# A change to a kernel

A Trainium2 kernel in raw Bass. Each change is traced through the code before it is run; then its result is given, and at the end why.

## The inputs

From the reference program:

~~~python
kernel_name = 'mk_gnn_ffn_d2_gnn_r8_8d4dd6'
~~~

The reference program's inputs, by name, type and shape:

~~~text
x: float32 [6250, 256]
src: int32 [206250]
dst: int32 [206250]
edge_attr_3: float32 [206250, 3]
L0_gnn_W: float32 [256, 256]
L0_gnn_a_src: float32 [8, 32]
L0_gnn_a_dst: float32 [8, 32]
L0_gnn_edge_W: float32 [256, 3]
L0_gnn_edge_b: float32 [256]
L0_gnn_bias: float32 [256]
L0_ffn_Wr: float32 [256, 8]
L0_ffn_br: float32 [8]
L0_ffn_ln_g: float32 [8, 256]
L0_ffn_ln_b: float32 [8, 256]
L0_ffn_W1: float32 [8, 256, 1024]
L0_ffn_b1: float32 [8, 1024]
L0_ffn_W2: float32 [8, 1024, 256]
L0_ffn_b2: float32 [8, 256]
L1_gnn_W: float32 [256, 256]
L1_gnn_attn_l: float32 [1, 8, 32]
L1_gnn_attn_r: float32 [1, 8, 32]
L1_gnn_bias: float32 [256]
L1_ffn_gate_w: float32 [256, 8]
L1_ffn_gate_b: float32 [8]
L1_ffn_w1: float32 [8, 256, 1024]
L1_ffn_b1: float32 [8, 1024]
L1_ffn_w2: float32 [8, 1024, 256]
L1_ffn_b2: float32 [8, 256]
~~~

## The kernel

This version passes the check below. Parts that the changes do not touch are left out, as marked.

~~~python
from contextlib import ExitStack
import numpy as np
import concourse.bass as bass
from concourse import mybir
F32 = mybir.dt.float32
BF16 = mybir.dt.bfloat16
I32 = mybir.dt.int32
ALU = mybir.AluOpType
ACT = mybir.ActivationFunctionType
AX_X = mybir.AxisListType.X
P = 128
N, D, E = 6250, 256, 206250
HEADS, DH = 8, 32
NT = -(-N // P)
NP = NT * P
EC = -(-E // P)
E_LAST = E - (P - 1) * EC
WIN = P // HEADS
STEP = 484
NI = -(-E // STEP)
IT = -(-NI // P)
MAXW = NI + -(-N // WIN)
WT = -(-(MAXW + 1) // P)
RB = 256
NR = P * EC // RB
CH = 4
CK = P
BE = CH * CK
# ... lines 29 to 38 stand in the diff
FLOOR = -1.0e20
EPS = 1e-5
ROW = D + HEADS
PAIRS = 9
K_ENC = PAIRS * 4
def semaphores(nc, ctx, prefix):
# ... lines 45 to 48 left out
    def sem(name):
        taken.append(nc.alloc_semaphore(prefix + name))
        return taken[-1]
    ctx.callback(retire)
    return sem
def hold(eng, sem, value, passed):
    eng.wait_ge(sem, value)
    eng.sem_inc(passed, 1)
def plan_phase(nc, io, dr):
    with ExitStack() as ctx:
        sb = lambda n, s, d: ctx.enter_context(nc.sbuf_tensor("pl_" + n, s, d))
        ps = lambda n, s: ctx.enter_context(nc.psum_tensor("pl_" + n, s, F32))
        sem = semaphores(nc, ctx, "pl_")
        dst_i = sb("dst_i", [P, EC], I32)
        src_i = sb("src_i", [P, EC], I32)
        dst_f = sb("dst_f", [P, EC], F32)
        pmax = sb("pmax", [P, EC], F32)
        smin = sb("smin", [P, EC], F32)
        attr = sb("attr", [P, EC, 3], F32)
# ... lines 68 to 75 stand in the diff
        allone = sb("allone", [P, P], F32)
        ends = sb("ends", [P, 4], F32)
        erow = sb("erow", [1, 4, P + 1], F32)
# ... lines 79 to 99 left out
        bwi = sb("bwi", [P, 2], I32)
        wi = sb("wi", [P, 1], I32)
        winb = sb("winb", [P, 3], F32)
        nbf = sb("nbf", [1, 4], F32)
        nbi = sb("nbi", [1, 4], I32)
        pt = ps("pt", [P, 512])
        pb = ps("pb", [P, 1024])
        pc = ps("pc", [P, 512])
# ... lines 108 to 114 stand in the diff
        s_wg = [sem(f"wg{k}") for k in range(4)]
        full = NI // P
        block = ctx.enter_context(nc.Block())
        @block.gpsimd
        def _(pool):
            nc.gpsimd.memset(ident[:, :], 0.0).then_inc(s_const, 1)
# ... lines 121 to 151 left out
            with pool.Fori(0, tiles) as u:
                hold(pool, s_bt, u * 2 + 1, s_go)
                pool.indirect_dma_start(winb[:, :], None, dr["win"][:, :],
                                        bass.IndirectOffsetOnAxis(wi[:, 0:1], 0)).then_inc(s_wq, 16)
        @block.sync
        def _(sp):
            sp.wait_ge(s_pad, 1)
            v = io["dst"]
            sp.dma_start(dst_i[0:P - 1, :], v[0:(P - 1) * EC].rearrange("(p e) -> p e", p=P - 1)).then_inc(s_in, 16)
            sp.dma_start(dst_i[P - 1:P, 0:E_LAST], v[(P - 1) * EC:E].rearrange("(p e) -> p e", p=1)).then_inc(s_in, 16)
            sp.wait_ge(s_pad, 3)
            v = io["edge_attr_3"]
            sp.dma_start(attr[0:P - 1, :, :], v[0:(P - 1) * EC, :].rearrange("(p e) c -> p e c", p=P - 1)).then_inc(s_attr, 16)
            sp.dma_start(attr[P - 1:P, 0:E_LAST, :], v[(P - 1) * EC:E, :].rearrange("(p e) c -> p e c", p=1)).then_inc(s_attr, 16)
# ... lines 166 to 176 stand in the diff
                    left = dr["pmax"][(full * P + s) * STEP:E:STEP]
                    sp.dma_start(vg[0:left.shape[0], s, full:full + 1], left.rearrange("(p e) -> p e", e=1)).then_inc(s_grid, 16)
                for s, name in ((0, "pmax"), (1, "smin")):
# ... lines 180 to 202 stand in the diff
                act.wait_ge(s_rest, i)
                nc.scalar.copy(part[:, i, :, :], rest[:, :, :]).then_inc(s_split, 1)
            act.wait_ge(s_pad, 7)
            act.wait_ge(s_split, 3)
            for i in range(3):
                for c in range(3):
                    act.dma_start(dr["attrp"][4 * i + c, 0:P * EC].rearrange("(p e) -> p e", p=P), part[:, i, c, :]).then_inc(s_tab, 16)
                act.dma_start(dr["attrp"][4 * i + 3, 0:P * EC].rearrange("(p e) -> p e", p=P),
                              ones[:, 0 if i == 0 else 1, :]).then_inc(s_tab, 16)
            act.dma_start(dr["attrp"][:, P * EC:EP], tail_b[:, :]).then_inc(s_tab, 16)
        @block.tensor
        def _(pe):
# ... lines 215 to 222 left out
            for s in range(2):
                for c in range(0, NR, 512):
                    mm = nc.tensor.matmul(pn[:, s, c:min(c + 512, NR)], allone[0:1, :], brow[0:1, s, c:min(c + 512, NR)],
# ... lines 226 to 230 left out
            for r in range(2):
                for t in range(IT):
                    mm = nc.tensor.matmul(pb[:, r * 512 + t * P:r * 512 + (t + 1) * P], iv[:, r, t:t + 1].to_broadcast([P, P]), ident[:, :],
# ... lines 234 to 236 left out
            for t in range(IT):
                mm = nc.tensor.matmul(pc[:, t * P:(t + 1) * P], iv[:, 2, t:t + 1].to_broadcast([P, P]), ident[:, :], start=True, stop=True)
# ... lines 239 to 243 left out
            for t in range(WT):
                mm = nc.tensor.matmul(pb[:, t * P:(t + 1) * P], cum[:, t:t + 1].to_broadcast([P, P]), ident[:, :],
# ... lines 246 to 248 left out
        def _(v):
            steps = [0]
            def done(ins):
                steps[0] += 1
                ins.then_inc(s_chain, 1)
                v.wait_ge(s_chain, steps[0])
# ... lines 255 to 262 left out
            nc.vector.memset(dst_i[:, :], PAD_DST).then_inc(s_pad, 1)
            nc.vector.memset(src_i[:, :], 0).then_inc(s_pad, 1)
            nc.vector.memset(attr[:, :, :], 0.0).then_inc(s_pad, 1)
            nc.vector.memset(tail_i[:, :], 0).then_inc(s_pad, 1)
            nc.vector.memset(tail_b[:, :], 0.0).then_inc(s_pad, 1)
# ... lines 268 to 273 stand in the diff
            done(nc.vector.tensor_tensor_scan(pmax[:, :], dst_f[:, :], dst_f[:, :], -1.0, ALU.max, ALU.max))
            done(nc.vector.tensor_tensor_scan(smin[:, ::-1], dst_f[:, ::-1], dst_f[:, ::-1], float(PAD_DST), ALU.min, ALU.min))
            done(nc.vector.tensor_copy(ends[:, 0:1], pmax[:, EC - 1:EC]))
# ... lines 277 to 378 left out
def node_phase(nc, io, dr, layer):
    first = layer == 0
    with ExitStack() as ctx:
        sb = lambda n, s, d: ctx.enter_context(nc.sbuf_tensor(f"n{layer}_" + n, s, d))
        ps = lambda n, s: ctx.enter_context(nc.psum_tensor(f"n{layer}_" + n, s, F32))
        sem = semaphores(nc, ctx, f"n{layer}_")
        U = 7
# ... lines 386 to 395 left out
        amask = sb("amask", [P, 2, HEADS], F32)
        amat = sb("amat", [P, 2, 2 * HEADS], F32)
        ident = sb("ident", [P, P], F32)
        ncol = sb("ncol", [P, NT], F32)
# ... lines 400 to 406 stand in the diff
        ps_h = ps("ps_h", [P, 2, 512])
        ps_t = ps("ps_t", [P, 2, 512])
        ps_a = ps("ps_a", [P, 2, 512])
        s_x = [sem(f"x{c}") for c in range(U)]
        s_w, s_const, s_zero, s_stat, s_var, s_std, s_xn, s_chain = (sem(n) for n in ("w", "const", "zero", "stat", "var", "std", "xn", "chain"))
        s_wt, s_wts, s_amat, s_xt, s_xts, s_h, s_hts, s_hrow, s_a, s_acp, s_pass, s_passp, s_xg, s_pa = (
            sem(n) for n in ("wt", "wts", "amat", "xt", "xts", "h", "hts", "hrow", "a", "acp", "pass", "passp", "xg", "pa"))
        s_st = [sem(f"st{k}") for k in range(U)]
        a_names = ("L0_gnn_a_src", "L0_gnn_a_dst") if first else ("L1_gnn_attn_l", "L1_gnn_attn_r")
        n_st = 16 * (3 if first else 2)
        slot = lambda k: k % 2
# ... lines 418 to 420 left out
        def _(sp):
# ... lines 422 to 426 left out
            for c in range(U):
                if first and c == U - 1:
# ... lines 429 to 431 left out
                    sp.dma_start(xs[0:N - (NT - 1) * P, NT - 1, :], io["x"][(NT - 1) * P:N, :]).then_inc(s_x[c], 16)
# ... lines 433 to 436 left out
            for k in range(U):
                sp.sem_inc(s_st[k], 16)
            with sp.Fori(0, NT // U) as i:
                for k in range(U):
                    hold(sp, s_hrow, i * U + (k + 3), s_pass)
                    hold(sp, s_acp, i * U + (k + 3), s_pass)
                    n0 = i * (U * P) + k * P
                    sp.dma_start(dr["table"][bass.ds(n0, P), :], row[:, k, :]).then_inc(s_st[k], 16)
# ... lines 445 to 451 stand in the diff
        def _(pool):
            nc.gpsimd.memset(ident[:, :], 0.0).then_inc(s_const, 1)
            nc.gpsimd.memset(amask[:, :, :], 1.0).then_inc(s_const, 1)
            pool.wait_ge(s_const, 2)
            nc.gpsimd.affine_select(out=ident[:, :], in_=ident[:, :], compare_op=ALU.not_equal, fill=1.0, base=0,
                                    pattern=[[-1, P]], channel_multiplier=1).then_inc(s_const, 1)
            nc.gpsimd.affine_select(out=amask[:, :, :], in_=amask[:, :, :], compare_op=ALU.is_ge, fill=0.0, base=0,
                                    pattern=[[P, 2], [-DH, HEADS]], channel_multiplier=1).then_inc(s_const, 1)
            pool.wait_ge(s_const, 4)
            nc.gpsimd.affine_select(out=amask[:, :, :], in_=amask[:, :, :], compare_op=ALU.is_ge, fill=0.0, base=DH - 1,
                                    pattern=[[-P, 2], [DH, HEADS]], channel_multiplier=-1).then_inc(s_const, 1)
# ... lines 463 to 465 left out
        def _(pe):
            pe.wait_ge(s_const, 6)
            pe.wait_ge(s_w, 48)
            if first:
                for o in range(2):
                    for i in range(2):
                        mm = nc.tensor.transpose(ps_x[:, i, o * P:(o + 1) * P], w_in[:, o, i * P:(i + 1) * P], ident[:, :])
# ... lines 473 to 475 left out
            def turn(i, k):
                hold(pe, s_xg, i * U + (k + 1), s_passp)
                hold(pe, s_xts, left(i, k), s_passp)
                for c in range(2):
                    mm = nc.tensor.transpose(ps_x[:, slot(k), c * P:(c + 1) * P], xg[:, k, c * P:(c + 1) * P], ident[:, :])
                mm.then_inc(s_xt, 1)
            def project(i, k):
# ... lines 483 to 485 left out
                for c in range(2):
                    nc.tensor.matmul(ps_h[:, slot(k), 0:D], xt[:, k, c, :], w[:, c, :], start=(c == 0), stop=(c == 1))
                for o in range(2):
                    for c in range(2):
                        mm = nc.tensor.matmul(ps_t[:, slot(k), o * P:(o + 1) * P], w[:, c, o * P:(o + 1) * P], xt[:, k, c, :],
                                              start=(c == 0), stop=(c == 1))
                mm.then_inc(s_h, 1)
            def logits(i, k):
# ... lines 494 to 500 stand in the diff
                turn(i, 1)
                for k in range(U):
# ... lines 503 to 509 left out
        def _(act):
            if first:
                act.wait_ge(s_wt, 1)
                nc.scalar.copy(w[:, :, :], ps_x[:, 0:2, 0:D]).then_inc(s_wts, 1)
# ... lines 514 to 536 left out
        def _(v):
            steps = [0]
# ... lines 539 to 562 left out
            v.sem_inc(s_var, 1)
            v.wait_ge(s_std, 1)
            done(nc.vector.reciprocal(rstd[:, :], std[:, :]))
            v.sem_inc(s_hts, 2)
            v.sem_inc(s_acp, 2)
            def normalise(i, k):
                t = i * U + k
                nc.vector.tensor_scalar(xg[:, k, :], xs[:, bass.ds(t, 1), :], mean[:, bass.ds(t, 1)], rstd[:, bass.ds(t, 1)],
                                        ALU.subtract, ALU.mult).then_inc(s_xg, 1)
# ... lines 572 to 578 stand in the diff
                nc.vector.tensor_copy(wcol[:, k, :, 1], ps_a[:, slot(k), HEADS:2 * HEADS])
                nc.vector.tensor_copy(row[:, k, D:ROW], ps_a[:, slot(k), 0:HEADS]).then_inc(s_acp, 1)
            with v.Fori(0, NT // U) as i:
# ... lines 582 to 588 left out
def edge_phase(nc, io, dr, layer):
    first = layer == 0
    with ExitStack() as ctx:
        sb = lambda n, s, d: ctx.enter_context(nc.sbuf_tensor(f"e{layer}_" + n, s, d))
        ps = lambda n, s: ctx.enter_context(nc.psum_tensor(f"e{layer}_" + n, s, F32))
        sem = semaphores(nc, ctx, f"e{layer}_")
        ident = sb("ident", [P, P], F32)
        hmask = sb("hmask", [P, 2, HEADS], F32)
        own_i = sb("own_i", [P, HEADS], I32)
        prow_i = sb("prow_i", [P, 1], I32)
        own = sb("own", [P, HEADS], F32)
# ... lines 600 to 608 stand in the diff
        encr = sb("encr", [P, 2, 2, BE], F32)
        bd = sb("bd", [P, 2, 2, P], F32)
        mask = sb("mask", [P, 2, BE], F32)
        x = sb("x", [P, BE], F32)
        z = sb("z", [P, BE], F32)
        lk = sb("lk", [P, 2, BE], F32)
        prob = sb("prob", [P, 2, BE], F32)
        pt = sb("pt", [P, 2, CH * P], F32)
        mx = sb("mx", [P, 4], F32)
        nmo = sb("nmo", [P, UN], F32)
        negm = sb("negm", [P, UN], F32)
        corr = sb("corr", [P, UN], F32)
        denb = sb("denb", [P, UN], F32)
        den = sb("den", [P, 3], F32)
        dia = sb("dia", [P, HEADS, DH], F32)
        dg = sb("dg", [P, DH], F32)
# ... lines 625 to 631 stand in the diff
        w_enc = sb("w_enc", [K_ENC, D], BF16)
        ps_e = ps("ps_e", [P, 2, 512])
        ps_s = ps("ps_s", [P, 2, 512])
        ps_t = ps("ps_t", [P, 2, 512])
        ps_o = ps("ps_o", [P, 2, 512])
        s_nb, s_const, s_w, s_wp, s_we, s_init = (sem(n) for n in ("nb", "const", "w", "wp", "we", "init"))
        s_load = [sem(f"load{k}") for k in range(UN)]
# ... lines 639 to 647 stand in the diff
            return eng.value_load(nbi[0:1, 0:1], min_val=1, max_val=MAXS)
        block = ctx.enter_context(nc.Block())
        @block.sync
        def _(sp):
            sp.dma_start(nbi[0:1, :], dr["nblk"][:, :]).then_inc(s_nb, 16)
            if first:
                with nc.allow_non_contiguous_dma(reason="a 256 x 3 matrix transposed, once"):
                    sp.dma_start(w_st[0:3, :], io["L0_gnn_edge_W"].rearrange("o c -> c o")).then_inc(s_w, 16)
                sp.dma_start(w_st[3:4, :], io["L0_gnn_edge_b"].rearrange("(a o) -> a o", a=1)).then_inc(s_w, 16)
                sp.wait_ge(s_wp, 1)
# ... lines 658 to 701 stand in the diff
            nc.gpsimd.memset(ident[:, :], 0.0).then_inc(s_const, 1)
            nc.gpsimd.memset(hmask[:, :, :], 1.0).then_inc(s_const, 1)
            pool.wait_ge(s_const, 2)
            nc.gpsimd.affine_select(out=ident[:, :], in_=ident[:, :], compare_op=ALU.not_equal, fill=1.0, base=0,
                                    pattern=[[-1, P]], channel_multiplier=1).then_inc(s_const, 1)
            nc.gpsimd.affine_select(out=hmask[:, :, :], in_=hmask[:, :, :], compare_op=ALU.is_ge, fill=0.0, base=0,
                                    pattern=[[P, 2], [-DH, HEADS]], channel_multiplier=1).then_inc(s_const, 1)
            pool.wait_ge(s_const, 4)
            nc.gpsimd.affine_select(out=hmask[:, :, :], in_=hmask[:, :, :], compare_op=ALU.is_ge, fill=0.0, base=DH - 1,
                                    pattern=[[-P, 2], [DH, HEADS]], channel_multiplier=-1).then_inc(s_const, 1)
# ... lines 712 to 726 stand in the diff
                    hold(pool, s_o, i * UN + (k + 2), s_pg)
                    gather(k, i + 1)
            for k in range(UN):
                hold(pool, s_rows[k], steps * (16 * CH) + 16 * CH, s_pg)
        @block.tensor
        def _(pe):
# ... lines 733 to 735 left out
            pe.sem_inc(s_o, 1)
# ... lines 737 to 742 left out
            def score(b, p):
# ... lines 744 to 751 left out
                for j in range(CH):
                    mm = nc.tensor.matmul(ps_s[:, p, j * CK:(j + 1) * CK], arep[0:CK, p, j, :, :].rearrange("p t h -> p (t h)"),
                                          ident[0:CK, 0:CK], start=not first, stop=True, skip_group_check=True)
                mm.then_inc(s_s, 1)
            def turn(b, p):
                hold(pe, s_exp, b + 1, s_pp)
                hold(pe, s_pt, b + 1, s_pp)
# ... lines 759 to 767 stand in the diff
                mm.then_inc(s_o, 1)
            def encs(b):
# ... lines 770 to 775 stand in the diff
            score(1, 1)
            encs(2)
            turn(0, 0)
            if not first:
                total(0, 0, 0)
            steps = steps_of(pe)
            with pe.Fori(0, steps) as i:
                for q in range(UN):
                    score(i * UN + (q + 2), q % 2)
                    if first:
# ... lines 786 to 792 stand in the diff
            if first:
                total(steps * UN, 0, 0)
            turn(steps * UN + 1, 1)
            total(steps * UN + 1, 1, 1)
        @block.scalar
        def _(act):
            act.sem_inc(s_relu, 1)
            act.sem_inc(s_pt, 1)
            def relu(b, p, half):
# ... lines 802 to 804 left out
                nc.scalar.activation(encr[:, p, half, :], ps_e[:, half, :], ACT.Relu).then_inc(s_relu, 1)
# ... lines 806 to 834 left out
            steps = steps_of(act)
# ... lines 836 to 846 left out
        def _(v):
# ... lines 848 to 858 left out
            if first:
# ... lines 860 to 862 left out
                nc.vector.tensor_tensor(w_rest[:, :], w_st[:, :], w_part[:, 0, :], ALU.subtract).then_inc(s_init, 1)
                v.wait_ge(s_init, 9)
                nc.vector.tensor_copy(w_part[:, 1, :], w_rest[:, :]).then_inc(s_init, 1)
                v.wait_ge(s_init, 10)
                nc.vector.tensor_tensor(w_rest[:, :], w_rest[:, :], w_part[:, 1, :], ALU.subtract).then_inc(s_init, 1)
                v.wait_ge(s_init, 11)
# ... lines 869 to 879 stand in the diff
            def counted(base):
                n = [0]
                def did(ins):
                    ins.then_inc(s_v, 1)
                    n[0] += 1
                    return base + n[0]
                return n, did
# ... lines 887 to 900 left out
            def sums_c(c_pos, k, did):
                need(c_pos)
                did(nc.vector.reciprocal(den[:, 2:3], den[:, 1:2]))
                return did(nc.vector.scalar_tensor_tensor(acc[:, :], acc[:, :], corr[:, k:k + 1], dg[:, :], ALU.mult, ALU.add))
            def sums_d(b, c_acc, k):
                need(c_acc)
                hold(v, s_out, b * 16 + 16, s_pv)
                nc.vector.tensor_scalar(res[:, k, :], acc[:, :], den[:, 2:3], None, ALU.mult).then_inc(s_fin, 1)
# ... lines 909 to 915 stand in the diff
                if inside:
                    c_den = sums_a(b - 2, p, kf, did)
                did(masks(kn, turns if k + 1 < UN else turns + 1, 1 - p))
                if inside:
                    c_pos = sums_b(c_den, did)
                else:
                    need(base)
                hold(v, s_s, b + 1, s_pv)
                nc.vector.tensor_tensor_reduce(
                    out=x[:, :], in0=ps_s[:, p, :], in1=mask[:, p, :], scale=1.0, scalar=3.0 * MASKED,
                    op0=ALU.add, op1=ALU.max, accum_out=mx[:, 0:1]).then_inc(s_a, 1)
                if inside:
                    c_acc = sums_c(c_pos, kf, did)
                if behind:
                    diagonal(kn, turns if k + 1 < UN else turns + 1, 1 - p)
                hold(v, s_a, b + 2, s_pv)
# ... lines 932 to 938 stand in the diff
                need(c_z)
                did(nc.vector.scalar_tensor_tensor(lk[:, p, :], x[:, :], wc[:, k, 1:2], z[:, :], ALU.add, ALU.max))
                need(c_lm)
# ... lines 942 to 951 stand in the diff
                diagonal(2, 0, 0)
            step(1, 1, 0, 1, 1 + SCO, False)
            steps = steps_of(v)
            before = 1 + 2 * SCO
# ... lines 956 to 962 stand in the diff
SUB = TB // P
EXP, FF = 8, 1024
FC = FF // P
DC = D // P
CAP = -(-(5 * N) // (4 * EXP))
# ... lines 968 to 971 left out
def ffn_phases(nc, io, dr, layer, src, out):
    first = layer == 0
# ... lines 974 to 981 left out
    with ExitStack() as outer:
# ... lines 983 to 988 left out
        with ExitStack() as ctx:
            sb = lambda n, s, d: ctx.enter_context(nc.sbuf_tensor(f"r{layer}_" + n, s, d))
            ps = lambda n, s: ctx.enter_context(nc.psum_tensor(f"r{layer}_" + n, s, F32))
            sem = semaphores(nc, ctx, f"r{layer}_")
# ... lines 993 to 998 left out
            ident = sb("ident", [P, P], F32)
# ... lines 1000 to 1026 left out
            s_w, s_const, s_zero, s_fill, s_sum, s_chain, s_stat, s_var, s_std, s_agu, s_xtn = (
                sem(n) for n in ("w", "const", "zero", "fill", "sum", "chain", "stat", "var", "std", "agu", "xtn"))
            s_xg, s_t, s_xT, s_l, s_lg, s_pick, s_cnt, s_slot, s_sc, s_pp, s_pa, s_pv, s_soft, s_exp, s_in = (
# ... lines 1030 to 1033 left out
            def _(sp):
                sp.wait_ge(s_zero, 2)
                for c in range(R):
                    rest = N - (NT - 1) * P
# ... lines 1038 to 1083 left out
            def _(pe):
                pe.wait_ge(s_const, 8)
                pe.wait_ge(s_w, 48)
                def turn(i, k):
                    hold(pe, s_xg, i * R + (k + 1), s_pp)
                    hold(pe, s_xT, i * R + (k + 1), s_pp)
                    for c in range(DC):
                        mm = nc.tensor.transpose(ps_x[:, pslot(k), c * P:(c + 1) * P], xg[:, k, c * P:(c + 1) * P], ident[:, :])
                    mm.then_inc(s_t, 1)
                def logits(i, k):
                    hold(pe, s_xT, i * R + (k + 3), s_pp)
                    for c in range(DC):
                        mm = nc.tensor.matmul(ps_l[:, bass.ds(i * R + k, 1), :], xT[:, k, c, :], wr[:, c, :], start=(c == 0), stop=(c == DC - 1))
# ... lines 1097 to 1123 left out
            def _(v):
                steps = [0]
# ... lines 1126 to 1139 left out
                for c in range(R):
                    v.wait_ge(s_x[c], 32 if first and c == R - 1 else 16)
                    v.wait_ge(s_ag[c % 2], 16 * (c // 2 + 1))
                    rows = xs[:, c * R:(c + 1) * R, :]
# ... lines 1144 to 1256 left out
        with ExitStack() as ctx:
            sb = lambda n, s, d: ctx.enter_context(nc.sbuf_tensor(f"x{layer}_" + n, s, d))
            ps = lambda n, s: ctx.enter_context(nc.psum_tensor(f"x{layer}_" + n, s, F32))
            sem = semaphores(nc, ctx, f"x{layer}_")
            ident = sb("ident", [P, P], F32)
# ... lines 1262 to 1269 left out
            hT = sb("hT", [P, 2, FC, TB], F32)
# ... lines 1271 to 1274 left out
            s_const, s_t, s_xT, s_h, s_act, s_y, s_yc, s_pp, s_pa, s_pv, s_ps = (
# ... lines 1276 to 1283 left out
            def _(sp):
                def load(b, k):
                    e = sp.value_load(tab_i[0:1, bass.ds(b, 1)], min_val=0, max_val=EXP - 1)
                    one = lambda name: io[name][bass.ds(e, 1)]
                    sp.dma_start(xin[:, k, :, :], xb[bass.ds(b * TB, TB), :].rearrange("(s p) d -> p s d", p=P)).then_inc(s_ldx[k], 16)
                    if first:
                        sp.dma_start(lng[:, k, :], one("L0_ffn_ln_g").rearrange("a (p c) -> (a p) c", c=DC)).then_inc(s_ldx[k], 16)
                        sp.dma_start(lnb[:, k, :], one("L0_ffn_ln_b").rearrange("a (p c) -> (a p) c", c=DC)).then_inc(s_ldx[k], 16)
                    sp.dma_start(w1[:, k, :, :], one(names["w1"]).rearrange("a (p c) f -> (a p) c f", c=DC)).then_inc(s_ldw[k], 16)
                    sp.dma_start(w2[:, k, :, :], one(names["w2"]).rearrange("a (p j) d -> (a p) j d", j=FC)).then_inc(s_ldw[k], 16)
                    sp.dma_start(b1[:, k, :], one(names["b1"]).rearrange("a (p j) -> (a p) j", j=FC)).then_inc(s_ldw[k], 16)
                    sp.dma_start(b2[:, k, :], one(names["b2"]).rearrange("a d -> (a d)").partition_broadcast(P)).then_inc(s_ldw[k], 16)
# ... lines 1296 to 1316 left out
            def _(pe):
                pe.wait_ge(s_const, 2)
                def turn(k):
                    for c in range(DC):
                        for s in range(SUB):
                            mm = nc.tensor.transpose(ps_x[:, c, s * P:(s + 1) * P],
# ... lines 1323 to 1327 left out
                with pe.Fori(0, pairs) as i:
                    for k in range(2):
                        hold(pe, s_ldw[k], i * n_ldw + n_ldw, s_pp)
                        hold(pe, s_xT, i * 2 + (k + 1), s_pp)
                        for j in range(FC):
                            hold(pe, s_act, i * (2 * FC) + (k * FC + j + 1), s_pp)
                            for c in range(DC):
                                mm = nc.tensor.matmul(ps_h[:, j % 4, 0:TB],
# ... lines 1336 to 1341 left out
                        for j in range(FC):
                            hold(pe, s_act, i * (2 * FC) + (k * FC + j + 5), s_pp)
                            for s in range(SUB):
                                mm = nc.tensor.matmul(ps_y[:, s, 0:D], hT[:, k, j, s * P:(s + 1) * P], w2[:, k, j, :],
# ... lines 1346 to 1358 left out
            def _(v):
# ... lines 1360 to 1371 left out
                with v.Fori(0, pairs) as i:
                    for k in range(2):
# ... lines 1374 to 1377 left out
                        for s in range(SUB):
                            ins = nc.vector.tensor_tensor(y[:, k, s, :], ps_y[:, s, 0:D], b2[:, k, :], ALU.add)
                        ins.then_inc(s_yc, 1)
        with ExitStack() as ctx:
            sb = lambda n, s, d: ctx.enter_context(nc.sbuf_tensor(f"c{layer}_" + n, s, d))
            sem = semaphores(nc, ctx, f"c{layer}_")
# ... lines 1384 to 1388 left out
            s_one, s_res, s_out, s_pv, s_ps, s_z, s_fl = (sem(n) for n in ("one", "res", "out", "pv", "ps", "z", "fl"))
# ... lines 1390 to 1399 left out
            def _(v):
# ... lines 1401 to 1403 left out
                with v.Fori(0, NT // R) as i:
                    for k in range(R):
                        t = i * R + k
                        row = xs[:, bass.ds(t, 1), :]
# ... lines 1408 to 1417 left out
                    if not first:
# ... lines 1419 to 1427 left out
                        rows = xs[:, bass.ds(i * R, R), :]
                        nc.vector.tensor_tensor(rows, rows, part[:, :, :], ALU.add).then_inc(s_res, R)
                        hold(v, s_res, i * R + R, s_pv)
            @block.sync
            def _(sp):
                rest = N - (NT - 1) * P
# ... lines 1434 to 1438 left out
                if not first:
                    sp.dma_start(out[(NT - 1) * P:N, :], xs[0:rest, NT - 1, :]).then_inc(s_out, 16)
                sp.wait_ge(s_out, 16 * R + (0 if first else 16))
# ... lines 1442 to 1450 stand in the diff
    return dr
def build(nc, io, out):
    dr = scratch(nc)
# ... lines 1454 to 1464 left out
def kernel(**inputs):
# ... lines 1466 to 1469 left out
    for name in _INS:
        a = np.ascontiguousarray(inputs[name])
        arrays[f"in_{name}_dram"] = a
        io[name] = nc.dram_tensor(f"in_{name}_dram", a.shape, mybir.dt.from_np(a.dtype), kind="ExternalInput").ap()
# ... lines 1474 to 1477 left out
~~~

## The check

Each version is built for the chip and then run in the instruction-level simulator with its race detector on. The run must end, and the outputs must be finite and agree with the reference within bounds. A version can fail by a data race, a semaphore race, a deadlock, NaN or inf, wrong values, a read of memory that it has not written, or a refusal by the build. The simulator fills memory that was never written with NaN and refuses most reads of bytes that still belong to an earlier tile.

## Change 1, to the kernel above

~~~diff
--- before.py
+++ after.py
@@ -29,10 +29,10 @@
 UN = 6
 TAIL = BE * (UN + 10)
 EP = P * EC + TAIL
-MAXB = MAXW * (-(-E // BE)) + P * 2
-MAXB = -(-MAXB // P) * P
 LAG = 2
-TAB = 2 * UN + LAG
+AHEAD = 2
+HALF_UN = UN // 2
+MAXB = -(-(MAXW + E // BE + 4 * UN) // P) * P
 PARTS = 12
 PAD_DST = 100000
 MASKED = -1.0e30
@@ -68,8 +68,10 @@
         rest = sb("rest", [P, 3, EC], F32)
         part = sb("part", [P, 3, 3, EC], BF16)
         ones = sb("ones", [P, 2, EC], BF16)
-        tail_i = sb("tail_i", [2, TAIL], I32)
+        tail_i = sb("tail_i", [P, TAIL // P], I32)
+        tail_f = sb("tail_f", [P, TAIL // P], F32)
         tail_b = sb("tail_b", [PARTS, TAIL], BF16)
+        src_f = sb("src_f", [P, EC], F32)
         zpad = sb("zpad", [NP - N, D], F32)
         ident = sb("ident", [P, P], F32)
         upper = sb("upper", [P, P], F32)
@@ -108,7 +110,7 @@
         pn = ps("pn", [P, 2, 1024])
         s_in, s_attr, s_pad, s_const, s_pe, s_tab = (sem(n) for n in ("in", "attr", "pad", "const", "pe", "tab"))
         s_out, s_row, s_wq, s_bt, s_rix, s_zp = (sem(n) for n in ("out", "row", "wq", "bt", "rix", "zp"))
-        s_pass, s_split, s_rest, s_bl, s_grid = (sem(n) for n in ("pass", "split", "rest", "bl", "grid"))
+        s_pass, s_split, s_rest, s_bl, s_grid, s_srcf, s_fill = (sem(n) for n in ("pass", "split", "rest", "bl", "grid", "srcf", "fill"))
         s_win, s_go, s_cp, s_step, s_chain, s_tile = (sem(n) for n in ("win", "go", "cp", "step", "chain", "tile"))
         s_ends, s_scan, s_final, s_iv, s_cumi, s_nb, s_cum, s_blk = (
             sem(n) for n in ("ends", "scan", "final", "iv", "cumi", "nb", "cum", "blk"))
@@ -166,11 +168,15 @@
             v = io["src"]
             sp.dma_start(src_i[0:P - 1, :], v[0:(P - 1) * EC].rearrange("(p e) -> p e", p=P - 1)).then_inc(s_bl, 16)
             sp.dma_start(src_i[P - 1:P, 0:E_LAST], v[(P - 1) * EC:E].rearrange("(p e) -> p e", p=1)).then_inc(s_bl, 16)
+            sp.wait_ge(s_pad, 7)
+            sp.wait_ge(s_zp, 3)
+            sp.dma_start(dr["blk"].rearrange("(p r) c -> p (r c)", p=P), tail_i[:, 0:(MAXB + P) * 4 // P]).then_inc(s_fill, 16)
+            sp.dma_start(dr["blkf"].rearrange("(p r) c -> p (r c)", p=P), tail_f[:, 0:MAXB // P]).then_inc(s_fill, 16)
             sp.wait_ge(s_final, 1)
             sp.dma_start(dr["pmax"].rearrange("(p e) -> p e", p=P), pmax[:, :]).then_inc(s_out, 16)
             sp.dma_start(dr["smin"].rearrange("(p e) -> p e", p=P), smin[:, :]).then_inc(s_out, 16)
             sp.wait_ge(s_out, 32)
-            sp.wait_ge(s_zp, 2)
+            sp.wait_ge(s_zp, 3)
             with nc.allow_non_contiguous_dma(reason="every STEP-th and every RB-th word of a sorted list, once"):
                 for s in range(2):
                     sp.dma_start(vg[:, s, 0:full], dr["pmax"][s * STEP:s * STEP + full * P * STEP:STEP].rearrange("(t p) -> p t", p=P)).then_inc(s_grid, 16)
@@ -180,23 +186,31 @@
                     sp.dma_start(brow[0:1, s, :], dr[name][RB - 1:P * EC:RB].rearrange("(a r) -> a r", a=1)).then_inc(s_grid, 16)
             sp.wait_ge(s_in, 32)
             sp.wait_ge(s_bl, 32)
-            for tile, name, r in ((dst_i, "dstp", 0), (src_i, "srcp", 1)):
+            sp.wait_ge(s_srcf, 1)
+            for tile, tail, name in ((dst_i, tail_i, "dstp"), (src_f, tail_f, "srcf")):
                 sp.dma_start(dr[name][0:P * EC].rearrange("(p e) -> p e", p=P), tile[:, :]).then_inc(s_tab, 16)
-                sp.dma_start(dr[name][P * EC:EP].rearrange("(p e) -> p e", p=1), tail_i[0:1, :]).then_inc(s_tab, 16)
+                sp.dma_start(dr[name][P * EC:EP].rearrange("(p e) -> p e", p=P), tail[:, :]).then_inc(s_tab, 16)
             sp.dma_start(dr["agg"][N:NP, :], zpad[:, :]).then_inc(s_tab, 16)
             sp.wait_ge(s_step, 1)
             sp.dma_start(dr["win"].rearrange("(t p) c -> p t c", p=P), win[:, :, :]).then_inc(s_win, 16)
             sp.dma_start(dr["nblk"][:, :], nbi[0:1, :]).then_inc(s_tab, 16)
+            sp.wait_ge(s_fill, 32)
             tiles = sp.value_load(nbi[0:1, 1:2], min_val=1, max_val=MAXB // P)
             with sp.Fori(0, tiles) as u:
                 hold(sp, s_bt, u * 2 + 2, s_pass)
-                sp.dma_start(dr["blk"][bass.ds(u * P, P), :], bwi[:, :]).then_inc(s_row, 16)
+                sp.dma_start(dr["blk"][bass.ds(u * P + AHEAD, P), 0:2], bwi[:, :]).then_inc(s_row, 16)
+                with nc.allow_non_contiguous_dma(reason="a column of the table of blocks"):
+                    sp.dma_start(dr["blk"][bass.ds(u * P + (AHEAD + UN + LAG), P), 2:3], bwi[:, 0:1]).then_inc(s_row, 16)
+                    sp.dma_start(dr["blk"][bass.ds(u * P, P), 3:4], bwi[:, 1:2]).then_inc(s_row, 16)
                 sp.dma_start(dr["blkf"][bass.ds(u * P, P), :], bw[:, 5:6]).then_inc(s_row, 16)
-                sp.wait_ge(s_row, u * 32 + 32)
+                sp.wait_ge(s_row, u * 64 + 64)
                 sp.sem_inc(s_blk, 1)
             sp.wait_ge(s_tab, 16 * (6 + 13))
         @block.scalar
         def _(act):
+            act.wait_ge(s_pad, 2)
+            act.wait_ge(s_bl, 32)
+            nc.scalar.copy(src_f[:, :], src_i[:, :]).then_inc(s_srcf, 1)
             act.wait_ge(s_attr, 32)
             nc.scalar.copy(part[:, 0, :, :], attr[:, :, :].rearrange("p e c -> p c e")).then_inc(s_split, 1)
             for i in range(1, 3):
@@ -268,6 +282,7 @@
             nc.vector.memset(ones[:, 0, :], 1.0).then_inc(s_pad, 1)
             nc.vector.memset(ones[:, 1, :], 0.0).then_inc(s_pad, 1)
             nc.vector.memset(zpad[:, :], 0.0).then_inc(s_zp, 1)
+            nc.vector.memset(tail_f[:, :], 0.0).then_inc(s_zp, 1)
             nc.vector.memset(vg[:, :, :], float(N)).then_inc(s_zp, 1)
             v.wait_ge(s_in, 32)
             done(nc.vector.tensor_copy(dst_f[:, :], dst_i[:, :]))
@@ -400,7 +415,7 @@
         eps = sb("eps", [P, 1], F32)
         xg = sb("xg", [P, U, D], F32)
         xt = sb("xt", [P, U, 2, P], F32)
-        ht = sb("ht", [P, U, 2, P], F32)
+        ht = sb("ht", [P, U, P, 2], F32)
         row = sb("row", [P, U, ROW], F32)
         wcol = sb("wcol", [P, U, HEADS, 2], F32)
         ps_x = ps("ps_x", [P, 2, 512])
@@ -445,7 +460,7 @@
                     sp.dma_start(dr["wcol"][bass.ds(n0, P), :], wcol[:, k, :, :].rearrange("p h c -> p (h c)")).then_inc(s_st[k], 16)
                     if first:
                         hold(sp, s_hts, i * U + (k + 3), s_pass)
-                        sp.dma_start(dr["hT"].rearrange("(c p) n -> p c n", p=P)[:, :, bass.ds(n0, P)], ht[:, k, :, :]).then_inc(s_st[k], 16)
+                        sp.dma_start(dr["hT"][:, bass.ds(n0 * 2, 2 * P)], ht[:, k, :, :].rearrange("p n c -> p (n c)")).then_inc(s_st[k], 16)
             for k in range(U):
                 sp.wait_ge(s_st[k], n_st * (NT // U) + 16)
         @block.gpsimd
@@ -494,7 +509,7 @@
                 hold(pe, s_hts, i * U + (k + 3), s_passp)
                 hold(pe, s_acp, left(i, k), s_passp)
                 for o in range(2):
-                    mm = nc.tensor.matmul(ps_a[:, slot(k), 0:2 * HEADS], ht[:, k, o, :], amat[:, o, :], start=(o == 0), stop=(o == 1))
+                    mm = nc.tensor.matmul(ps_a[:, slot(k), 0:2 * HEADS], ht[:, k, :, o], amat[:, o, :], start=(o == 0), stop=(o == 1))
                 mm.then_inc(s_a, 1)
             with pe.Fori(0, NT // U) as i:
                 turn(i, 0)
@@ -572,7 +587,7 @@
             def copy_ht(i, k):
                 hold(v, s_h, i * U + (k + 1), s_pass)
                 hold(v, s_st[k], i * n_st + 16, s_pass)
-                nc.vector.tensor_copy(ht[:, k, :, :], ps_t[:, slot(k), 0:D].rearrange("p (c n) -> p c n", c=2)).then_inc(s_hts, 1)
+                nc.vector.tensor_copy(ht[:, k, :, :], ps_t[:, slot(k), 0:D].rearrange("p (c n) -> p n c", c=2)).then_inc(s_hts, 1)
             def copy_a(i, k):
                 hold(v, s_a, i * U + (k + 1), s_pass)
                 nc.vector.tensor_copy(wcol[:, k, :, 0], ncol[:, bass.ds(i * U + k, 1)].to_broadcast([P, HEADS]))
@@ -600,9 +615,10 @@
         prow = sb("prow", [P, 1], F32)
         dstb = sb("dstb", [P, UN, BE], I32)
         idx = sb("idx", [P, UN, CH], I32)
+        idf = sb("idf", [HALF_UN * CH, 2, P], F32)
         wc = sb("wc", [P, UN, 2], F32)
-        nf = sb("nf", [P, UN], F32)
-        htw = sb("htw", [P, UN, 2, WIN], F32)
+        nf = sb("nf", [P, MAXB], F32)
+        htw = sb("htw", [P, UN, WIN, 2], F32)
         at = sb("at", [K_ENC, UN, BE], BF16)
         rows = sb("rows", [P, UN, CH, ROW], F32)
         arep = sb("arep", [P, 2, CH, WIN, HEADS], F32)
@@ -625,7 +641,7 @@
         acc = sb("acc", [P, DH], F32)
         res = sb("res", [P, UN, DH], F32)
         nbi = sb("nbi", [1, 4], I32)
-        tab = sb("tab", [1, TAB, 2], I32)
+        tab = sb("tab", [1, MAXB + P, 4], I32)
         w_st = sb("w_st", [4, D], F32)
         w_rest = sb("w_rest", [4, D], F32)
         w_part = sb("w_part", [4, 3, D], BF16)
@@ -639,9 +655,10 @@
         s_rows = [sem(f"rows{k}") for k in range(UN)]
         s_enc, s_relu, s_bd, s_s, s_a, s_lk, s_exp, s_t, s_pt, s_o, s_fin, s_out = (
             sem(n) for n in ("enc", "relu", "bd", "s", "a", "lk", "exp", "t", "pt", "o", "fin", "out"))
-        s_rep, s_tab = sem("rep"), sem("tab")
+        s_rep, s_tab, s_nf, s_tr, s_ix = (sem(n) for n in ("rep", "tab", "nf", "tr", "ix"))
+        s_idf, s_ixd = ([sem(f"{n}{k}") for k in range(2)] for n in ("idf", "ixd"))
         s_v, s_pv, s_pp, s_pa, s_ps, s_pg = (sem(n) for n in ("v", "pv", "pp", "pa", "ps", "pg"))
-        n_load = 16 * (6 if first else 4)
+        n_load = 16 * (4 if first else 2)
         MAXS = MAXB // UN - 2
         def steps_of(eng):
             eng.wait_ge(s_nb, 16)
@@ -658,44 +675,91 @@
                 for k in range(3):
                     for i in range(3):
                         sp.dma_start(w_enc[12 * k + 4 * i:12 * k + 4 * i + 4, :], w_part[:, k, :]).then_inc(s_we, 16)
-            def fetch(step):
-                sp.dma_start(tab[0:1, :, :].rearrange("a r c -> a (r c)"),
-                             dr["blk"][bass.ds(step * UN, TAB), :].rearrange("(a r) c -> a (r c)", a=1)).then_inc(s_tab, 16)
-                hold(sp, s_tab, step * 16 + 16, s_ps)
-            def load(b, k, r):
-                n = sp.value_load(tab[0:1, r, 0:1], min_val=0, max_val=N)
-                e = sp.value_load(tab[0:1, r, 1:2], min_val=0, max_val=EP - BE)
-                with nc.allow_non_contiguous_dma(reason="a chunk holds consecutive edges, one to a partition"):
-                    sp.dma_start(idx[0:CK, k, :], dr["srcp"][bass.ds(e, BE)].rearrange("(j p) -> p j", j=CH)).then_inc(s_load[k], 16)
+            sp.dma_start(tab[0:1, :, :].rearrange("a r c -> a (r c)"), dr["blk"].rearrange("(a r) c -> a (r c)", a=1)).then_inc(s_tab, 16)
+            sp.dma_start(nf[:, :], dr["blkf"].rearrange("b c -> (b c)").partition_broadcast(P)).then_inc(s_nf, 16)
+            sp.wait_ge(s_tab, 16)
+            def entry(b):
+                _, (n, e, behind, ahead) = nc.values_load_multi_w_load_instructions(
+                    tab[0:1, (slice(b + AHEAD, b + AHEAD + 1) if isinstance(b, int) else bass.ds(b + AHEAD, 1)), 0:4],
+                    engines=[sp.engine], min_val=0, max_val=EP - BE)
+                n, behind = nc.s_assert_within(n, 0, N), nc.s_assert_within(behind, 0, N)
+                return n, e, behind, ahead
+            def load(k, n, e):
                 sp.dma_start(dstb[:, k, :], dr["dstp"][bass.ds(e, BE)].partition_broadcast(P)).then_inc(s_load[k], 16)
                 sp.dma_start(wc[:, k, :], dr["wcol"][bass.ds(n, WIN), :].rearrange("t (h c) -> (t h) c", c=2)).then_inc(s_load[k], 16)
-                sp.dma_start(nf[:, k:k + 1], dr["blkf"][bass.ds(b, 1), 0:1].rearrange("a c -> (a c)").partition_broadcast(P)).then_inc(s_load[k], 16)
                 if first:
                     sp.dma_start(at[:, k, :], dr["attrp"][:, bass.ds(e, BE)].unsqueeze(0).to_broadcast([3, PARTS, BE])).then_inc(s_load[k], 16)
-                    sp.dma_start(htw[:, k, :, :], dr["hT"].rearrange("(c p) n -> p c n", p=P)[:, :, bass.ds(n, WIN)]).then_inc(s_load[k], 16)
-            def store(b, k):
-                n = sp.value_load(tab[0:1, k, 0:1], min_val=0, max_val=N)
+                    sp.dma_start(htw[:, k, :, :].rearrange("p t c -> p (t c)"), dr["hT"][:, bass.ds(n * 2, 2 * WIN)]).then_inc(s_load[k], 16)
+            def sources(k, e):
+                half, r = k // HALF_UN, k % HALF_UN * CH
+                sp.dma_start(idf[r:r + CH, half, :], dr["srcf"][bass.ds(e, BE)].rearrange("(j p) -> j p", p=P)).then_inc(s_idf[half], 16)
+            def columns(gen, half):
+                w = HALF_UN * CH
+                return (idx[:, half * HALF_UN:(half + 1) * HALF_UN, :].rearrange("p k j -> p (k j)"),
+                        dr["idxT"][:, bass.ds(gen * (2 * w) + half * w, w)])
+            def keep_idx(gen, half):
+                hold(sp, s_ix, gen * 2 + (half + 1), s_ps)
+                tile, row = columns(gen, half)
+                sp.dma_start(row, tile).then_inc(s_ixd[half], 16)
+            def load_idx(gen, half):
+                tile, row = columns(gen, half)
+                sp.dma_start(tile, row).then_inc(s_ixd[half], 16)
+            def store(b, k, n):
                 hold(sp, s_out, b * 16 + 16 * UN, s_ps)
                 hold(sp, s_fin, b + 3, s_ps)
                 sp.dma_start(dr["agg"][bass.ds(n, WIN), :].rearrange("t (h c) -> (t h) c", c=DH), res[:, k, :]).then_inc(s_out, 16)
-            fetch(0)
+            if first:
+                for k in range(UN):
+                    n, e, _, _ = entry(k)
+                    sources(k, e)
+            else:
+                for half in range(2):
+                    load_idx(0, half)
             for k in range(UN):
-                load(k, k, k)
+                n, e, _, _ = entry(k)
+                load(k, n, e)
+            if first:
+                keep_idx(0, 0)
+                for k in range(UN, UN + LAG + AHEAD):
+                    hold(sp, s_tr, 1 if k - UN < HALF_UN else 2, s_ps)
+                    n, e, _, _ = entry(k)
+                    sources(k % UN, e)
             for k in range(LAG):
                 hold(sp, s_lk, k + 1, s_ps)
-                load(UN + k, k, UN + k)
+                n, e, _, _ = entry(UN + k)
+                load(k, n, e)
             sp.sem_inc(s_out, 16 * UN)
             steps = steps_of(sp)
             with sp.Fori(0, steps) as i:
                 for k in range(UN):
                     hold(sp, s_lk, i * UN + (k + LAG + 1), s_ps)
-                    load(i * UN + (UN + LAG + k), (k + LAG) % UN, UN + LAG + k)
-                    store(i * UN + k, k)
-                fetch(i + 1)
+                    n, e, behind, ahead = entry(i * UN + (UN + LAG + k))
+                    load((k + LAG) % UN, n, e)
+                    if first:
+                        slot = (k + LAG + AHEAD) % UN
+                        gen = 1 + (k + LAG + AHEAD) // UN
+                        hold(sp, s_tr, i * 2 + ((gen - 1) * 2 + slot // HALF_UN + 1), s_ps)
+                        sources(slot, ahead)
+                    store(i * UN + k, k, behind)
+                    if first and k == 0:
+                        keep_idx(i, 1)
+                    if first and k == HALF_UN:
+                        keep_idx(i + 1, 0)
+                    if not first and k == 0:
+                        load_idx(i + 1, 0)
+                    if not first and k == HALF_UN:
+                        load_idx(i + 1, 1)
+            if first:
+                keep_idx(steps, 1)
             for k in range(2):
-                store(steps * UN + k, k)
+                _, _, behind, _ = entry(steps * UN + (UN + LAG + k))
+                store(steps * UN + k, k, behind)
             for k in range(UN):
                 hold(sp, s_load[k], steps * n_load + n_load * (2 if k < LAG else 1), s_ps)
+            for half in range(2):
+                hold(sp, s_ixd[half], steps * 16 + 16, s_ps)
+                if first:
+                    hold(sp, s_idf[half], steps * (16 * HALF_UN) + 16 * (HALF_UN + (HALF_UN if half == 0 else 1)), s_ps)
             hold(sp, s_out, steps * (16 * UN) + 16 * (UN + 2), s_ps)
         @block.gpsimd
         def _(pool):
@@ -712,15 +776,17 @@
             nc.gpsimd.iota(prow_i[:, :], pattern=[[0, 1]], base=0, channel_multiplier=1).then_inc(s_const, 1)
             nc.gpsimd.iota(own_i[:, :], pattern=[[1, HEADS]], base=0, channel_multiplier=0).then_inc(s_const, 1)
             def gather(k, turns):
-                hold(pool, s_load[k], turns * n_load + n_load, s_pg)
+                half = k // HALF_UN
+                if k % HALF_UN == 0:
+                    if first:
+                        hold(pool, s_ix, turns * 2 + (half + 1), s_pg)
+                    else:
+                        hold(pool, s_ixd[half], turns * 16 + 16, s_pg)
                 for j in range(CH):
                     pool.indirect_dma_start(rows[0:CK, k, j, :], None, dr["table"][:, :],
                                             bass.IndirectOffsetOnAxis(idx[0:CK, k, j:j + 1], 0)).then_inc(s_rows[k], 16)
             for k in range(UN):
-                pool.wait_ge(s_load[k], n_load)
-                for j in range(CH):
-                    pool.indirect_dma_start(rows[0:CK, k, j, :], None, dr["table"][:, :],
-                                            bass.IndirectOffsetOnAxis(idx[0:CK, k, j:j + 1], 0)).then_inc(s_rows[k], 16)
+                gather(k, 0)
             steps = steps_of(pool)
             with pool.Fori(0, steps) as i:
                 for k in range(UN):
@@ -759,9 +825,15 @@
                 for j in range(CH):
                     mm = nc.tensor.transpose(ps_t[:, p, j * P:(j + 1) * P], prob[:, p, j * CK:(j + 1) * CK], ident[:, :])
                 mm.then_inc(s_t, 1)
-            def total(b, k, p):
+            def lists(gen, half, p, at_col):
+                hold(pe, s_idf[half], gen * (16 * HALF_UN) + 16 * HALF_UN, s_pp)
+                w = HALF_UN * CH
+                nc.tensor.transpose(ps_o[:, p, at_col:at_col + w], idf[:, half, :], ident[0:w, 0:w]).then_inc(s_tr, 1)
+            def total(b, k, p, turns=None):
                 hold(pe, s_pt, b + 2, s_pp)
                 hold(pe, s_fin, b + 1, s_pp)
+                if first and turns is not None and k % HALF_UN == 1:
+                    lists(turns + 1, k // HALF_UN, p, D)
                 for j in range(CH):
                     mm = nc.tensor.matmul(ps_o[:, p, 0:D], pt[0:CK, p, j * P:(j + 1) * P], rows[0:CK, k, j, 0:D],
                                           start=(j == 0), stop=(j == CH - 1))
@@ -770,6 +842,9 @@
                 for half in range(2):
                     if first:
                         enc(b, b, 0, half)
+            if first:
+                for half in range(2):
+                    lists(0, half, 0, D + half * HALF_UN * CH)
             encs(0)
             score(0, 0)
             encs(1)
@@ -786,7 +861,7 @@
                         enc(i * UN + (q + 3), (q + 3) % UN, i + (q + 3) // UN, 0)
                     turn(i * UN + (q + 1), (q + 1) % 2)
                     if first:
-                        total(i * UN + q, q, q % 2)
+                        total(i * UN + q, q, q % 2, i)
                         enc(i * UN + (q + 3), (q + 3) % UN, i + (q + 3) // UN, 1)
                     else:
                         total(i * UN + (q + 1), (q + 1) % UN, (q + 1) % 2)
@@ -869,11 +944,18 @@
                 nc.vector.tensor_copy(w_part[:, 2, :], w_rest[:, :]).then_inc(s_wp, 1)
             v.sem_inc(s_a, 1)
             v.sem_inc(s_fin, 2)
+            def take(gen, half, p, at_col):
+                hold(v, s_tr, gen * 2 + (half + 1), s_pv)
+                if not isinstance(gen, int):
+                    hold(v, s_ixd[half], gen * 16, s_pv)
+                w = HALF_UN * CH
+                nc.vector.tensor_copy(idx[:, half * HALF_UN:(half + 1) * HALF_UN, :].rearrange("p k j -> p (k j)"),
+                                      ps_o[:, p, at_col:at_col + w]).then_inc(s_ix, 1)
             def diagonal(k, turns, p):
                 hold(v, s_load[k], turns * n_load + n_load, s_pv)
                 for half in range(2):
                     ins = nc.vector.tensor_tensor(bd[:, p, half, :].rearrange("p (t h) -> p t h", h=HEADS),
-                                                  htw[:, k, half, :].unsqueeze(2).to_broadcast([P, WIN, HEADS]),
+                                                  htw[:, k, :, half].unsqueeze(2).to_broadcast([P, WIN, HEADS]),
                                                   hmask[:, half, :].unsqueeze(1).to_broadcast([P, WIN, HEADS]), ALU.mult)
                 ins.then_inc(s_bd, 1)
             FIN, SCO = 6, 6
@@ -909,7 +991,7 @@
             def finish(b, p, k, base):
                 _, did = counted(base)
                 sums_d(b, sums_c(sums_b(sums_a(b, p, k, did), did), k, did), k)
-            def step(b, k, turns, p, base, sums):
+            def step(b, k, turns, p, base, sums, gen=None):
                 n, did = counted(base)
                 kn, kp, kf = (k + 1) % UN, (k - 1) % UN, (k - 2) % UN
                 inside, behind = sums and not first, sums and first
@@ -932,7 +1014,7 @@
                 c_mx = did(nc.vector.tensor_scalar(mx[:, 1:2], mx[:, 0:1], wc[:, k, 1:2], -1.0, ALU.add, ALU.mult))
                 c_z = did(nc.vector.tensor_scalar(z[:, :], x[:, :], wc[:, k, 1:2], 0.2, ALU.add, ALU.mult))
                 need(c_mx)
-                did(nc.vector.tensor_tensor(nmo[:, k:k + 1], negm[:, kp:kp + 1], nf[:, k:k + 1], ALU.subtract))
+                did(nc.vector.tensor_tensor(nmo[:, k:k + 1], negm[:, kp:kp + 1], nf[:, (slice(b, b + 1) if isinstance(b, int) else bass.ds(b, 1))], ALU.subtract))
                 c_lm = did(nc.vector.scalar_tensor_tensor(mx[:, 2:3], mx[:, 1:2], 0.2, mx[:, 1:2], ALU.mult, ALU.min))
                 if inside:
                     sums_d(b - 2, c_acc, kf)
@@ -942,10 +1024,16 @@
                 nc.vector.scalar_tensor_tensor(negm[:, k:k + 1], mx[:, 2:3], -FLOOR, nmo[:, k:k + 1], ALU.min, ALU.min).then_inc(s_lk, 1)
                 assert n[0] == SCO + (FIN if inside else 0), n
                 if behind:
+                    if kf % HALF_UN == 1:
+                        hold(v, s_o, b, s_pv)
+                        take(gen, kf // HALF_UN, p, D)
                     finish(b - 2, p, kf, base + SCO)
             if first:
+                for half in range(2):
+                    take(0, half, 0, D + half * HALF_UN * CH)
                 diagonal(0, 0, 0)
                 diagonal(1, 0, 1)
+            v.wait_ge(s_nf, 16)
             masks(0, 0, 0).then_inc(s_v, 1)
             step(0, 0, 0, 0, 1, False)
             if first:
@@ -956,7 +1044,7 @@
             with v.Fori(0, steps) as i:
                 for q in range(UN):
                     step(i * UN + (q + 2), (q + 2) % UN, i + (q + 2) // UN, q % 2,
-                         i * (UN * (FIN + SCO)) + (q * (FIN + SCO) + before), True)
+                         i * (UN * (FIN + SCO)) + (q * (FIN + SCO) + before), True, i + 1)
             for q in range(2):
                 finish(steps * UN + q, q, q, steps * (UN * (FIN + SCO)) + (before + q * FIN))
 TB = 256
@@ -1442,9 +1530,9 @@
 def scratch(nc):
     dr = {}
     for name, shape, dt in (("pmax", [P * EC], F32), ("smin", [P * EC], F32), ("win", [WT * P, 3], F32), ("nblk", [1, 4], I32),
-                            ("dstp", [EP], I32), ("srcp", [EP], I32), ("attrp", [PARTS, EP], BF16),
-                            ("blk", [MAXB, 2], I32), ("blkf", [MAXB, 1], F32),
-                            ("table", [NP, ROW], F32), ("wcol", [NP, 2 * HEADS], F32), ("hT", [D, NP], F32),
+                            ("dstp", [EP], I32), ("srcf", [EP], F32), ("attrp", [PARTS, EP], BF16),
+                            ("blk", [MAXB + P, 4], I32), ("blkf", [MAXB, 1], F32), ("idxT", [P, MAXB * CH], I32),
+                            ("table", [NP, ROW], F32), ("wcol", [NP, 2 * HEADS], F32), ("hT", [P, 2 * NP], F32),
                             ("agg", [NP, D], F32), ("x2", [NP, D], F32),
                             ("xb", [(max_blocks(2) + 4) * TB + 2 * P, D], F32), ("yb", [(max_blocks(2) + 4) * TB + 2 * P, D], F32)):
         dr[name] = nc.dram_tensor("sc_" + name, shape, dt).ap()
~~~

### Trace

1. Hunks in order.
- Constants: `MAXB` shrinks; `AHEAD = 2`, `HALF_UN = 3`; `TAB` goes.
- Plan tiles: `tail_i` becomes [128, 64]; `tail_f`, `src_f` are new; semaphores `s_srcf`, `s_fill`.
- Plan SP: zero fill of `blk` and `blkf`; `s_zp` waits at 3; `srcf` replaces `srcp`; four DMAs per tile on `s_row`.
- Plan ACT and DVE: copy into `src_f`; memset of `tail_f`.
- Node phase: `ht` and `hT` interleaved as (n, c).
- Edge tiles: `idf`, wide `nf`, whole table in `tab`; semaphores `s_nf`, `s_tr`, `s_ix`, `s_idf`, `s_ixd`; `n_load` 64 or 32.
- Edge SP: `entry`, `sources`, `keep_idx`, `load_idx`. Pool: gathers wait on `s_ix` or `s_ixd`.
- PE `lists` writes `ps_o` columns 256 onward; DVE `take` reads them into `idx`.
- Scratch: `idxT`, new shapes.

2. Numbers. EC = 1612, NI = 427, MAXW = 427 + 391 = 818, E // BE = 402. MAXB = ceil(1244 / 128) · 128 = 1280; TAIL = 8192. The fill reads `tail_i[:, 0:44]` (1408 · 4 / 128) and `tail_f[:, 0:10]`, both inside 64 columns. The shifted column ends at row 9 · 128 + 10 + 128 = 1290 < 1408. `tab` takes 22528 bytes and `nf` 5120.

3. Plan phase. `s_pad` 7 covers the `tail_i` memset, `s_zp` 3 the `tail_f` memset. `sp.wait_ge(s_fill, 32)` precedes the table writes. The three `blk` DMAs name disjoint columns, and 64 per tile matches four DMAs. `src_f` is copied behind `s_bl` 32 and stored behind `s_srcf`. `s_tab` still counts 4 + 1 + 1 from SP. Closed.

4. Table meaning. `entry(b)` reads row b + 2. Columns 0:2 give block b. Column 2 of row r holds n of block r − 10, so entry(i·6 + 8 + k) yields block i·6 + k, which `store` needs. Column 3 yields e of block b + 2 = i·6 + 10 + k, slot (k + 4) % 6. Both agree with their users. Node phase: the copy, the `ht[:, k, :, o]` operand, the store at 2·n0 and the load at 2·n all use (n, c).

5. `s_idf`, first layer. The prologue gives each half 48, then blocks 6, 7, 8 raise half 0 to 96 and block 9 raises half 1 to 64. `lists(1, 0)` waits for 96, with the next half 0 `sources` held on `s_tr` 3. `lists(1, 1)` waits for 96: blocks 10, 11 come at k = 0, 1 on `s_tr` 2. Each refill of `idf` follows the transpose that read it. The tail waits 48·steps + 96 and 48·steps + 64 match.

6. Is `idx` overwritten under a gather, first layer? `take(gen, 0)` runs at q = 1, b = 6i + 3, kf = 1, behind `hold(v, s_o, b)`. With `pe.sem_inc(s_o, 1)`, total(b′) leaves b′ + 2, so this is total(6i + 1). The gather of block 6i + 2 also reads half 0; its completion is awaited on ACT in `repeat` (left out), ahead of `score`, and DVE has passed `s_s` ≥ b + 1 earlier in `step`. Plausibly closed; the deciding wait is unprinted. `keep_idx` reads are covered by `hold(v, s_ixd[half], gen * 16)`: keep_idx(0, 0) gives 16 for gen 1.

7. PSUM. `lists` in `total` sits behind `s_fin` ≥ b + 1, that is finish(b − 2), and take precedes finish on DVE in a step of the same parity. The take waits for `s_o`, so the matmul group in that bank has ended. Prologue: both `lists` write bank 0 of `ps_o`, columns 256:268 and 268:280. `take(0, 0)` waits only `s_tr` ≥ 1 and reads bank 0, while `lists(0, 1)` waits only on `s_idf[1]` and then writes the same bank. Nothing orders DVE's read with that second transpose. The Trainium skill, "PSUM — Partial Sum Buffer", states that two engines in one bank and quadrant collide even on disjoint columns. A possible bank conflict in the first layer, met at its very start.

8. Progress, first layer. SP at k = 0 needs `s_lk` 3 (step 2), `s_fin` 3 (finish(0), behind step 2), and `s_ix` 2. Step 3 needs `s_tr` 3, from total(1) at PE q = 1, which needs `s_idf[0]` 96 from the prologue. At k = 2 SP needs `s_tr` 3; at k = 5 (slot 3, gen 2) `s_tr` 4, from total(4), needing blocks 10, 11. Pool `gather(0, 1)` needs `s_ix` 3 from step 3, long before score(6). No cycle appears. The last take(steps, 1) falls at q = 4, so keep_idx(steps, 1) is met. The final `s_ixd` hold of 16·steps + 16 matches both halves.

9. Second layer, `load_idx(i + 1, 0)` at k = 0. It overwrites `idx` slots 0 to 2 after `s_lk` ≥ 6i + 3 (step 6i + 2 done, so score(6i + 2) and its rows) and `s_fin` ≥ 6i + 3. Gathers of blocks 6i to 6i + 2 have then completed. At k = 3, `s_lk` ≥ 6i + 6 covers block 6i + 5. Pool waits `s_ixd` ≥ 16·turns + 16. The next load is issued only after gathers that passed that wait. Generations 0 to steps of `idxT` were all stored by layer 0. Closed.

10. Semaphore counts with two DMAs in flight. `keep_idx(i + 1, 0)` waits `s_ix`, which follows take's wait on the previous store, so one DMA is in flight per `s_ixd` half. `s_idf` waits are full multiples of 48, and step 5 holds the next generation back. In the prologue, blocks 6 to 8 wait `s_tr` 1 and block 9 `s_tr` 2, after PE's waits for 48. `s_load` waits use the new `n_load`: four DMAs in layer 0, two in layer 1.

11. Other reads. `nf` is read behind `v.wait_ge(s_nf, 16)` and `blkf` is fully filled. Rows past the computed tiles are zero, giving n = 0 and e = 0, valid loads. The fp32 to int32 copy is exact for indices below 6250. The transpose uses a [12, 128] input with `ident[0:12, 0:12]` and output [128, 12]; the wait for `ident` on PE is left out. In `total`, the `start=True` matmul clears written-bits of the bank but not the data at column 256, and take reads only data. total(0) writes bank 0 behind `s_pt`, downstream of `diagonal`, which follows both takes on DVE. The builder calls in `entry` cannot be judged from printed lines; the Trainium skill does not say.

12. Weighing. Steps 3 to 6 and 8 to 11 close or rest on unprinted waits. Step 7 leaves one unordered pair: `take(0, 0, 0, D)` reading bank 0 of `ps_o` against `lists(0, 1, 0, D + 12)` writing it, with `s_tr` ≥ 1 the only wait. The columns are disjoint, so a byte-level detector would pass it, and a timing-based one would fire only if the two overlap; DVE comes late through its `s_init` chain, which makes an overlap unlikely but does not order it. No earlier fault is shown in the plan or node phase. The forecast is a PSUM bank conflict at the start of the first edge phase, with a pass as the next most likely result.

Verdict before the run: it fails with a data race (chance of passing: 36 in 100).

### Result

The version failed with a data race.

~~~text
PsumBankConflict: PSUM bank conflict (core 0): PE WRITE(e0_ps_o) and the earlier DVE READ(e0_ps_o) both use PSUM bank 6, partitions 0-31, and nothing orders them: the earlier instruction is DVE instruction #479 and engine PE is only synchronized with DVE instructions through #478.
Prior Instruction I-4221 : DVE TensorCopy out=[dt.int32@e0_idx_set:[[24, 128], [1, 12]]] in=[dt.float32@e0_ps_o_set+256:[[1024, 128], [1, 12]]]  update:S[e0_ix]++1
Current Instruction I-3483 :  PE Matmult out=[dt.float32@e0_ps_o_set+268:[[1024, 128], [1, 12]]] in=[dt.float32@e0_ident_set:[[128, 12], [1, 12]], dt.float32@e0_idf_set+128:[[256, 12], [1, 128]]] start_tensor_calc=True stop_tensor_calc=True is_transpose=True tile_size=(32, 128) tile_position=(0, 0)  update:S[e0_tr]++1
  Fi
~~~

## Trying a fix

Step 7 found this. DVE instruction #479, the copy from `e0_ps_o` column 256, is `take(0, 0, 0, D)`; the PE transpose into column 268 is `lists(0, 1, 0, D + 12)`. PE is ordered only through DVE #478. Both transposes must finish before the first prologue read.

~~~diff
--- before.py
+++ after.py
@@ -1030,4 +1030,5 @@
                     finish(b - 2, p, kf, base + SCO)
             if first:
+                v.wait_ge(s_tr, 2)
                 for half in range(2):
                     take(0, half, 0, D + half * HALF_UN * CH)
~~~

`s_tr` reaches 2 only when both prologue transposes have completed, so neither can meet a read of bank 0. PE needs only the `sources` DMAs for them, and DVE already waited for 2 before its second copy, so no deadlock is added. Loop reads already wait on `s_o`. The remaining risk is a second fault in the index pipeline or the second layer, neither of which this run necessarily reached. Chance of passing: 69 in 100.

The patched version passed the check.

The pass confirms that `v.wait_ge(s_tr, 2)` removes the reported pair, and the check found no second failure; the patched version was not run on a chip. It cures the fault: the first copy now follows both transposes into bank 0. Two claims are too strong. "must finish" overlooks a separate bank for each half, or a wait that holds the second transpose behind the first copy. "PE needs only the `sources` DMAs" omits `ident`, which `lists` also reads.

## Why change 1 failed

The deciding rule is in the Trainium skill, "PSUM — Partial Sum Buffer": two engines that access one bank and quadrant at once collide even on disjoint columns. The check applies it as a demand for order. Before the change `ps_o` had no spare-column transposes, and `total` wrote a slot only behind `s_fin`. On a chip an overlap would raise `PSUM_COLLISION` and could give wrong gather indices, per that page; whether the two overlap in time is not run.

The trace in hindsight. Step 7 decided it, and named the exact pair. Step 12's doubt is settled: the detector works per bank and on ordering, so disjoint columns and a late DVE do not help. The message also names the DVE read as the earlier access, so DVE did not come late in this run. The chance of 36 was too generous for an unordered pair in printed lines. Step 6 rested on the unprinted wait in `repeat`; step 11 rested on the unprinted `ident` wait, on the builder calls in `entry`, and on a chain through `diagonal` some of whose PE and ACT waits are left out. The patched version left all of these as they were and passed, so none of them failed the check. Step 10 calls every `s_idf` wait a multiple of 48; that holds for the waits in `lists`, while the last wait on `s_idf[1]` is for 48·steps + 64, the whole count, and is safe for that reason. The trace named no second fault, and none showed.

To carry over. When a change packs two TensorE outputs into one PSUM bank and quadrant and another engine reads the first on a wait that covers only the first, check what orders that read against the second write; disjoint columns do not separate them. Give each its own bank, make the read wait for both writes, or make the second write wait for the read.
